# A change to a kernel

A Trainium2 kernel in Tile for eight cores. Each change is traced through the code before it is run; then its result is given, and at the end why.

## The inputs

From the reference program:

~~~python
kernel_name = 'mk_xattn_seq_d2_seqx_r4_a4f9e6'
~~~

The reference program's inputs, by name, type and shape, before any split over the cores:

~~~text
x: bfloat16 [2, 1024, 256]
ctx_1024: bfloat16 [2, 77, 256]
L0_xattn_Wq: bfloat16 [256, 256]
L0_xattn_bq: bfloat16 [256]
L0_xattn_Wk: bfloat16 [256, 256]
L0_xattn_bk: bfloat16 [256]
L0_xattn_Wv: bfloat16 [256, 256]
L0_xattn_bv: bfloat16 [256]
L1_xattn_sa_in_w: bfloat16 [768, 256]
L1_xattn_sa_in_b: bfloat16 [768]
L1_xattn_sa_out_w: bfloat16 [256, 256]
L1_xattn_sa_out_b: bfloat16 [256]
L1_xattn_ln1_g: bfloat16 [256]
L1_xattn_ln1_b: bfloat16 [256]
L1_xattn_cq_w: bfloat16 [256, 256]
L1_xattn_cq_b: bfloat16 [256]
L1_xattn_ck_w: bfloat16 [256, 256]
L1_xattn_ck_b: bfloat16 [256]
L1_xattn_cv_w: bfloat16 [256, 256]
L1_xattn_cv_b: bfloat16 [256]
L1_xattn_co_w: bfloat16 [256, 256]
L1_xattn_co_b: bfloat16 [256]
L1_xattn_ln2_g: bfloat16 [256]
L1_xattn_ln2_b: bfloat16 [256]
L1_xattn_w1: bfloat16 [1024, 256]
L1_xattn_b1: bfloat16 [1024]
L1_xattn_w2: bfloat16 [256, 1024]
L1_xattn_b2: bfloat16 [256]
L1_xattn_ln3_g: bfloat16 [256]
L1_xattn_ln3_b: bfloat16 [256]
~~~

## The kernel

This version passes the check below.

~~~python
import functools
from concourse import mybir, bass
from concourse.masks import make_identity
from concourse.libnrt import (
    TRN2_NUM_CORES_PER_NODE,
    PhysicalAddress,
    get_dma_mask_from_physical,
    logical_to_physical_core_id,
)
from concourse.kernels.custom_comms.operand import DstId, remote_transfer
F32 = mybir.dt.float32
BF = mybir.dt.bfloat16
I32 = mybir.dt.int32
AF = mybir.ActivationFunctionType
ALU = mybir.AluOpType
AX = mybir.AxisListType
EN = mybir.EngineType
NODE = TRN2_NUM_CORES_PER_NODE
KC = 77
EPS = 1e-5
BIG = 1e30
def input_shard_spec():
    return {
        "x": ("core_a", ("core_b", "hbm"), None),
        "ctx_1024": ("core_a", None, None),
    }
@functools.cache
def exchange_plan(node_id_4):
    phys_of = [logical_to_physical_core_id(lg, node_id_4, trn_type="TRN2") for lg in range(NODE)]
    progs = {}
    for lg, ps in enumerate(phys_of):
        chip = lg - lg % 8
        rank = lg % 8
        taken, writes = 0, []
        for x in (1, 2, 3):
            pd = phys_of[chip + (rank ^ x)]
            free = get_dma_mask_from_physical(ps, pd) & ~taken
            mine = [e for e in range(16) if free >> e & 1][:5]
            assert len(mine) == 5
            engines = sum(1 << e for e in mine)
            taken |= engines
            writes.append((x - 1, pd, engines))
        progs[ps] = writes
    return progs
def kernel(tc, ins, outs):
    nc = tc.nc
    with (
        tc.sbuf_pool(name="cst", bufs=1) as cst,
        tc.sbuf_pool(name="pp", bufs=4) as pp,
        tc.sbuf_pool(name="sm", bufs=2) as sm,
        tc.psum_pool(name="psS", bufs=2) as psS,
        tc.psum_pool(name="psO", bufs=2) as psO,
        tc.psum_pool(name="psM", bufs=2) as psM,
    ):
        xrk = cst.tile([128, 2, 3, 256], BF, name="xrk")
        xrv = cst.tile([128, 2, 3, 272], BF, name="xrv")
        every = cst.tile([128, 2, 8, 256], BF, name="every")
        with tc.collective(replica_groups=[list(range(8))], shared_outs=[xrk[:], xrv[:], every[:]], sems=6) as cc:
            body(tc, nc, ins, outs, cst, pp, sm, psS, psO, psM, xrk, xrv, every, cc)
def body(tc, nc, ins, outs, cst, pp, sm, psS, psO, psM, xrk, xrv, every, cc):
    L0 = lambda n: ins["L0_xattn_" + n]
    L1 = lambda n: ins["L1_xattn_" + n]
    mtile = lambda shape, dt, nm: psM.tile(shape, dt, name=nm, tag="M")
    s2tile = lambda shape, dt, nm: psS.tile(shape, dt, name=nm, tag="S")
    omk = lambda shape, dt, nm: psO.tile(shape, dt, name=nm, tag="O")
    otile = lambda: psO.tile([128, 16, 17], F32, name="O", tag="O")
    U32 = mybir.dt.uint32
    row1 = lambda ap: ap.rearrange("(o n) -> o n", o=1)
    two = lambda ap: ap.rearrange("(a b) -> a b", b=128)
    sab = L1("sa_in_b")
    x_sb = cst.tile([128, 2, 256], BF, name="x_sb")
    wq_n = cst.tile([128, 2, 256], BF, name="wq_n")
    ctx_sb = cst.tile([KC, 256], BF, name="ctx_sb")
    wk_n = cst.tile([128, 2, 256], BF, name="wk_n")
    wv = cst.tile([128, 2, 256], BF, name="wv")
    vA_ = cst.tile([4, 128], BF, name="vecsA")
    vL_ = cst.tile([8, 128], BF, name="vecsL")
    vB_ = cst.tile([14, 128], BF, name="vecsB")
    bvB = cst.tile([KC, 256], BF, name="bvB")
    nc.sync.dma_start(out=x_sb[:], in_=ins["x"][0].rearrange("(t p) d -> p t d", p=128))
    nc.scalar.dma_start(out=wq_n[:], in_=L0("Wq").rearrange("(c p) o -> p c o", p=128))
    nc.sync.dma_start(out=vA_[0:2, :], in_=two(L0("bq")))
    nc.sync.dma_start(out=vA_[2:4, :], in_=two(L0("bk")))
    nc.scalar.dma_start(out=ctx_sb[:], in_=ins["ctx_1024"][0])
    nc.sync.dma_start(out=wk_n[:], in_=L0("Wk").rearrange("(c p) o -> p c o", p=128))
    nc.sync.dma_start(out=wv[:], in_=L0("Wv").rearrange("(c p) o -> p c o", p=128))
    def load_nat(name, a, d, eng):
        t = cst.tile([128, a, d], BF, name=name + "_n")
        eng.dma_start(out=t[:], in_=L1(name).rearrange("(a p) d -> p a d", p=128))
        return t
    sa_n = load_nat("sa_in_w", 6, 256, nc.sync)
    ck_n = load_nat("ck_w", 2, 256, nc.sync)
    so_n = load_nat("sa_out_w", 2, 256, nc.sync)
    cq_n = load_nat("cq_w", 2, 256, nc.sync)
    cv_n = load_nat("cv_w", 2, 256, nc.sync)
    co_n = load_nat("co_w", 2, 256, nc.sync)
    w1_n = load_nat("w1", 8, 256, nc.sync)
    w2_n = load_nat("w2", 2, 1024, nc.sync)
    b1r = cst.tile([4, 2, 128], BF, name="b1r")
    for i, ap in enumerate((L1("cq_b"), L1("ck_b"), sab[512:768], L1("ln2_g"), L1("ln2_b"), L1("ln3_g"), L1("ln3_b"))):
        nc.sync.dma_start(out=vB_[2 * i:2 * i + 2, :], in_=two(ap))
    biasB = cst.tile([128, 4, 256], BF, name="biasB")
    for r, n in enumerate(("sa_out_b", "cv_b", "co_b", "b2")):
        nc.sync.dma_start(out=biasB[:, r, :], in_=row1(L1(n)).to_broadcast([128, 256]))
    nc.sync.dma_start(out=b1r[:], in_=L1("b1").rearrange("(f k m) -> k f m", f=2, k=4))
    sel4 = cst.tile([4, 4, 128], BF, name="sel4")
    zf = cst.tile([128, 512], BF, name="zf")
    nc.vector.memset(zf[:].bitcast(U32), 0)
    dum = cst.tile([1, 1], F32, name="dum")
    nc.vector.memset(dum[:], 0.0)
    ident = cst.tile([128, 128], BF, name="ident")
    make_identity(nc, ident[:])
    nident = cst.tile([128, 128], BF, name="nident")
    wqM = cst.tile([128, 2, 2, 2, 128], BF, name="wqM")
    saT = cst.tile([128, 2, 768], BF, name="saT")
    cqT = cst.tile([128, 2, 256], BF, name="cqT")
    nc.vector.memset(wqM[:].bitcast(U32), 0)
    ones_c = cst.tile([128, 1], BF, name="ones_c")
    nc.vector.memset(ones_c[:], 1.0)
    vA0 = cst.tile([KC, 16, 17], BF, name="vA0")
    nc.vector.memset(vA0[:, :, 16:17], 1.0)
    kvk = [cst.tile([128, 256], BF, name=f"kvk{t}") for t in range(2)]
    kvv = [cst.tile([128, 272], BF, name=f"kvv{t}") for t in range(2)]
    kT_v = lambda ap: ap.rearrange("p (h n) -> p h n", h=2)
    vA_v = lambda ap: ap.rearrange("p (h e) -> p h e", e=17)
    for t in range(2):
        nc.vector.memset(vA_v(kvv[t][:])[:, :, 16:17], 1.0)
    vA1 = cst.tile([KC, 16, 17], BF, name="vA1")
    nc.vector.memset(vA1[:, :, 16:17], 1.0)
    neghalf = cst.tile([128, 1], F32, name="neghalf")
    ebase = cst.tile([128, 1], F32, name="ebase")
    nc.vector.memset(neghalf[:], -0.5)
    nc.vector.memset(ebase[:], 1.2840254166877414)
    nc.gpsimd.dma_start(out=bvB[:], in_=row1(L0("bv")).to_broadcast([KC, 256]))
    nc.gpsimd.dma_start(out=vL_[4:6, :], in_=two(L1("ln1_g")))
    nc.gpsimd.dma_start(out=vL_[6:8, :], in_=two(L1("ln1_b")))
    nc.gpsimd.dma_start(out=vL_[0:4, :], in_=two(sab[0:512]))
    unpad = lambda ap: ap.rearrange("p (h e) -> p h e", e=16)
    par = lambda ap, e: ap.rearrange("p a (j e d) -> p a j e d", e=2, d=16)[:, :, :, e, :]
    with tc.manual_schedule(engines={EN.PE, EN.Activation, EN.DVE}):
        def fill(mk, n, w=512):
            f = mk([128, 512], F32, "fill")
            for _ in range(n):
                nc.tensor.matmul(f[:, 0:w], lhsT=zf[:, 0:128], rhs=zf[:, 0:w], start=True, stop=True)
        fill(mtile, 4)
        fill(mtile, 1, 256)
        nc.scalar.activation(dum[:], dum[:], AF.Exp)
        mE = cst.tile([128, 2], F32, name="mE")
        m8 = cst.tile([128, 8], F32, name="m8")
        nc.vector.reduce_sum(mE[:], ident[:].rearrange("p (j e d) -> p e j d", e=2, d=16), axis=AX.XY)
        xT = cst.tile([128, 2, 2, 128], BF, name="xT")
        px = mtile([128, 2, 2, 128], BF, "px")
        for t in range(2):
            for c in range(2):
                nc.tensor.transpose(px[:, t, c, :], x_sb[:, t, c * 128:(c + 1) * 128], ident[:])
        nc.vector.tensor_copy(xT[:], px[:])
        for e in range(2):
            (nc.vector.tensor_copy if e else nc.scalar.copy)(
                par(wqM[:, :, :, e, :].rearrange("p c h n -> p (c h) n"), e),
                par(wq_n[:].rearrange("p c (h n) -> p (c h) n", h=2), e))
        fill(mtile, 1)
        pvec = omk([128, 4], BF, "pvec")
        nc.tensor.transpose(pvec[:], vA_[:], ident[0:4, 0:4])
        colA = cst.tile([128, 2, 2], F32, name="colA")
        nc.vector.tensor_copy(colA[:].rearrange("p a b -> p (a b)"), pvec[:])
        colQ = cst.tile([128, 2, 2], F32, name="colQ")
        nc.vector.tensor_tensor(out=colQ[:], in0=colA[:, 0].unsqueeze(2).to_broadcast([128, 2, 2]),
                                in1=mE[:].unsqueeze(1).to_broadcast([128, 2, 2]), op=ALU.mult)
        def qproj(ps, t, hf):
            for e in range(2):
                for c in range(2):
                    nc.tensor.matmul(ps[:, e, :], lhsT=wqM[:, c, hf, e, :], rhs=xT[:, t, c, :], start=(c == 0), stop=(c == 1))
        def addcol(out, ps, cols, act):
            n = out.shape[1]
            if act:
                for g in range(n):
                    nc.scalar.activation(out[:, g, :], ps[:, g, :], AF.Identity, bias=cols[:, g:g + 1])
            else:
                nc.vector.tensor_tensor(out=out, in0=ps, in1=cols.unsqueeze(2).to_broadcast([128, n, out.shape[2]]), op=ALU.add)
        qT0 = [cst.tile([128, 2, 2, 128], BF, name=f"qT0_{t}") for t in range(2)]
        kT0 = cst.tile([128, 2, KC], BF, name="kT0")
        pqs = [[mk([128, 2, 128], F32, "pq") for mk in (s2tile, omk)] for t in range(2)]
        ctxT = cst.tile([128, 2, KC], BF, name="ctxT")
        qproj(pqs[0][0], 0, 0)
        addcol(qT0[0][:, 0], pqs[0][0][:], colQ[:, 0], False)
        pc = mtile([128, 2, 128], BF, "pc")
        for c in range(2):
            nc.tensor.transpose(pc[:, c, 0:KC], ctx_sb[:, c * 128:(c + 1) * 128], ident[0:KC, 0:KC])
        nc.scalar.copy(ctxT[:], pc[:, :, 0:KC])
        qproj(pqs[0][1], 0, 1)
        addcol(qT0[0][:, 1], pqs[0][1][:], colQ[:, 1], True)
        pk = mtile([128, 2, KC], F32, "pk")
        for hf in range(2):
            for c in range(2):
                nc.tensor.matmul(pk[:, hf, :], lhsT=wk_n[:, c, hf * 128:(hf + 1) * 128], rhs=ctxT[:, c, :], start=(c == 0), stop=(c == 1))
        addcol(kT0[:], pk[:], colA[:, 1], False)
        for hf in range(2):
            qproj(pqs[1][hf], 1, hf)
        def scores(S, np_, kT, q, jp):
            for hf in range(2):
                for b in range(2):
                    c0 = b * 512 + hf * 256
                    r = slice(64 * jp + 32 * b, 64 * jp + 32 * b + 32)
                    nc.tensor.matmul(S[0:np_, c0:c0 + 256], lhsT=kT[r, hf, :],
                                     rhs=q[r, hf, :, :].rearrange("p e n -> p (e n)"),
                                     start=True, stop=True, tile_position=(64 * jp + 32 * b, 0))
        def pvmm(O, Pm, np_, vA, jp, start, last):
            for hf in range(2):
                for b in range(2):
                    for e in range(2):
                        h = 8 * hf + 4 * jp + 2 * b + e
                        c0 = b * 512 + hf * 256 + e * 128
                        nc.tensor.matmul(O[:, h, :], lhsT=Pm[0:np_, c0:c0 + 128], rhs=vA[:, h, :],
                                         start=start, stop=start or (last and hf + b + e == 3))
        def expu(S, np_):
            Pm = pp.tile([128, 1024], BF, name="Pm")
            nc.scalar.activation(Pm[0:np_, :], S[0:np_, :], AF.Exp, scale=0.25)
            return Pm
        def step(gen, n=1):
            for _ in range(n):
                if next(gen, "end") == "end":
                    return False
            return True
        ckT = cst.tile([128, 2, 256], BF, name="ckT")
        cvT = cst.tile([128, 2, 256], BF, name="cvT")
        soT = cst.tile([128, 2, 256], BF, name="soT")
        coT = cst.tile([128, 2, 256], BF, name="coT")
        w1T = cst.tile([128, 2, 1024], BF, name="w1T")
        w2T = cst.tile([128, 8, 256], BF, name="w2T")
        colL = cst.tile([128, 8], F32, name="colL")
        bd = cst.tile([128, 2, 8, KC], BF, name="bd")
        colB = cst.tile([128, 14], F32, name="colB")
        colBb = cst.tile([128, 14], BF, name="colBb")
        kT1 = cst.tile([128, 2, KC], BF, name="kT1")
        cbB = biasB[:, 2:4, :]
        x1 = cst.tile([128, 2, 256], F32, name="x1")
        def evac(out, in_, act):
            (nc.scalar.copy if act else nc.vector.tensor_copy)(out, in_)
        def prep_sa():
            for c in range(2):
                pt = mtile([128, 6, 128], BF, "pt")
                for o in range(6):
                    nc.tensor.transpose(pt[:, o, :], sa_n[:, o, c * 128:(c + 1) * 128], ident[:])
                evac(saT[:, c, :], pt[:].rearrange("p a n -> p (a n)"), True)
                yield
            pvl = s2tile([128, 8], BF, "pvl")
            nc.tensor.transpose(pvl[:], vL_[:], ident[0:8, 0:8])
            nc.vector.tensor_copy(colL[:], pvl[:])
            yield
        def wT(nat, na, nd, out, act, mk=mtile):
            k = max(1, 4 // na)
            for c0 in range(0, nd, k):
                kk = min(k, nd - c0)
                pt = mk([128, kk, na, 128], BF, "pt")
                for c in range(kk):
                    for o in range(na):
                        nc.tensor.transpose(pt[:, c, o, :], nat[:, o, (c0 + c) * 128:(c0 + c + 1) * 128], ident[:])
                evac(out[:, c0:c0 + kk, :], pt[:].rearrange("p c a n -> p c (a n)"), act)
                yield
        def prep_a():
            pvb = mtile([128, 14], BF, "pvecB")
            nc.tensor.transpose(pvb[:], vB_[:], ident[0:14, 0:14])
            nc.vector.tensor_copy(colB[:], pvb[:])
            nc.vector.tensor_copy(colBb[:], pvb[:])
            yield
            pk1 = mtile([128, 2, KC], F32, "pk1")
            for hf in range(2):
                for c in range(2):
                    nc.tensor.matmul(pk1[:, hf, :], lhsT=ckT[:, c, hf * 128:(hf + 1) * 128], rhs=ctxT[:, c, :], start=(c == 0), stop=(c == 1))
            nc.vector.tensor_tensor(out=kT1[:], in0=pk1[:], in1=colB[:, 2:4].unsqueeze(2).to_broadcast([128, 2, KC]), op=ALU.add)
            for hf in range(2):
                nc.gpsimd.tensor_tensor(out=bd[:, hf], in0=kT1[:, hf, :].unsqueeze(1).to_broadcast([128, 8, KC]),
                                        in1=m8[:].unsqueeze(2).to_broadcast([128, 8, KC]), op=ALU.mult)
            yield
            pb = mtile([128, 256], F32, "prso")
            for c in range(2):
                nc.tensor.matmul(pb[:], lhsT=colBb[:, 4 + c:5 + c].to_broadcast([128, 128]), rhs=soT[:, c, :], start=(c == 0), stop=(c == 1))
            rsoB = cst.tile([128, 256], F32, name="rsoB")
            nc.vector.tensor_tensor(out=rsoB[:], in0=pb[:], in1=biasB[:, 0, :], op=ALU.add)
            for t in range(2):
                nc.gpsimd.tensor_tensor(out=x1[:, t, :], in0=x1[:, t, :], in1=rsoB[:], op=ALU.add)
            yield
        def prep_b():
            pv1 = mtile([KC, 256], F32, "pv1")
            for c in range(2):
                nc.tensor.matmul(pv1[:], lhsT=ctxT[:, c, :], rhs=cvT[:, c, :], start=(c == 0), stop=(c == 1))
            nc.vector.tensor_tensor(out=vA1[:, :, 0:16], in0=unpad(pv1[:]), in1=unpad(biasB[0:KC, 1, :]), op=ALU.add)
            yield
        def prep_w():
            for c in range(2):
                for o0 in range(0, 8, 4):
                    pt = mtile([128, 4, 128], BF, "pt")
                    for o in range(4):
                        nc.tensor.transpose(pt[:, o, :], w1_n[:, o0 + o, c * 128:(c + 1) * 128], ident[:])
                    nc.vector.tensor_copy(w1T[:, c, o0 * 128:(o0 + 4) * 128], pt[:].rearrange("p a n -> p (a n)"))
                    yield
            yield from wT(w2_n, 2, 8, w2T, False)
        def prep_all():
            yield from wT(co_n, 2, 2, coT, False)
            yield from prep_a()
            yield from prep_b()
            yield from prep_w()
        prep = prep_all()
        O0 = [otile() for t in range(2)]
        LU = [(t, jp) for t in range(2) for jp in range(2)]
        Ss, Ps = {}, {}
        psa = prep_sa()
        def l0_S(i):
            t, jp = LU[i]
            Ss[i] = s2tile([128, 1024], F32, "S")
            scores(Ss[i], KC, kT0, qT0[t], jp)
        def l0_PV(i):
            t, jp = LU[i]
            pvmm(O0[t], Ps[i], KC, vA0, jp, True, False)
        l0_S(0)
        l0_S(1)
        Ps[0] = expu(Ss[0], KC)
        Ps[1] = expu(Ss[1], KC)
        for hf in range(2):
            addcol(qT0[1][:, hf], pqs[1][hf][:], colQ[:, hf], False)
        pv = mtile([KC, 256], F32, "pv")
        for c in range(2):
            nc.tensor.matmul(pv[:], lhsT=ctxT[:, c, :], rhs=wv[:, c, :], start=(c == 0), stop=(c == 1))
        nc.vector.tensor_tensor(out=vA0[:, :, 0:16], in0=unpad(pv[:]), in1=unpad(bvB[:]), op=ALU.add)
        nc.vector.reduce_sum(m8[:], ident[:].rearrange("p (j d) -> p j d", j=8), axis=AX.X)
        nc.vector.tensor_copy(sel4[:], ident[0:4, 0:4].unsqueeze(2).to_broadcast([4, 4, 128]))
        nc.vector.tensor_scalar(nident[:], ident[:], -1.0, None, op0=ALU.mult)
        l0_S(2)
        Ps[2] = expu(Ss[2], KC)
        l0_PV(0)
        l0_PV(1)
        l0_S(3)
        Ps[3] = expu(Ss[3], KC)
        step(psa, 2)
        l0_PV(2)
        step(wT(ck_n, 2, 2, ckT, True))
        same = exchange_plan(0) == exchange_plan(1)
        def recip(O, out):
            nc.vector.reciprocal(out, O[:, :, 16])
        def normalize(O, rc, out_ap):
            nc.vector.tensor_tensor(out=out_ap, in0=O[:, :, 0:16],
                                    in1=rc.unsqueeze(2).to_broadcast([128, 16, 16]), op=ALU.mult)
        def flag_a(sums):
            mx = sm.tile([128, 1], F32, name="mx")
            nc.vector.tensor_reduce(mx[:], sums, axis=AX.X, op=ALU.max)
            ind = sm.tile([128, 1], BF, name="ind")
            nc.vector.tensor_scalar(ind[:], mx[:], BIG, None, op0=ALU.is_gt)
            return ind
        def flag_b(ind, nm, mk=mtile):
            pf = mk([1, 1], F32, "pf")
            nc.tensor.matmul(pf[:], lhsT=ind[:], rhs=ones_c[:], start=True, stop=True)
            fl = cst.tile([1, 1], I32, name="fl_" + nm)
            nc.vector.tensor_copy(fl[:], pf[:])
            return fl
        def flag(sums, nm):
            return flag_b(flag_a(sums), nm)
        def load_flag(fl):
            return nc.values_load(fl[:], engines=[EN.PE, EN.DVE, EN.Pool, EN.SP, EN.Activation])
        def slow_attention(qsel, kTl, vAl, att):
            nk = len(kTl)
            kk = kTl[0].shape[2]
            halves = [range(k0, min(k0 + 4, nk)) for k0 in range(0, nk, 4)]
            for hf in range(2):
                with tc.For_i(0, 8, 1) as i8:
                    qs = sm.tile([128, 128], BF, name="sl_q")
                    qsel(qs, hf, i8)
                    Sl = []
                    m = sm.tile([128, 2], F32, name="sl_m")
                    for i, ks in enumerate(halves):
                        S = mtile([128, len(ks), kk], F32, "Sslow")
                        Sl.append(S)
                        for k in ks:
                            nc.tensor.matmul(S[:, k - ks[0], :], lhsT=qs[:], rhs=kTl[k][:, hf, :], start=True, stop=True)
                        nc.vector.tensor_reduce(m[:, i:i + 1], S[:], axis=AX.XY, op=ALU.max)
                    if len(halves) == 2:
                        nc.vector.tensor_tensor(out=m[:, 0:1], in0=m[:, 0:1], in1=m[:, 1:2], op=ALU.max)
                    d = sm.tile([128, nk, kk], F32, name="sl_d", tag="sl_d")
                    for i, ks in enumerate(halves):
                        nc.vector.tensor_scalar(d[:, ks[0]:ks[-1] + 1], Sl[i][:], m[:, 0:1], None, op0=ALU.subtract)
                    df = d[:].rearrange("p a b -> p (a b)")
                    Pq = sm.tile([128, nk, kk], BF, name="sl_p", tag="sl_p")
                    nc.gpsimd.tensor_tensor(out=Pq[:].rearrange("p a b -> p (a b)"), in0=ebase[:].to_broadcast([128, nk * kk]), in1=df, op=ALU.pow)
                    pt = mtile([128, nk, 128], BF, "sl_t")
                    for k in range(nk):
                        nc.tensor.transpose(pt[0:kk, k, :], Pq[:, k, :], ident[:])
                    PT = sm.tile([128, nk, 128], BF, name="sl_pt", tag="sl_pt")
                    nc.vector.tensor_copy(PT[0:kk], pt[0:kk])
                    po = mtile([128, 17], F32, "sl_o")
                    head = lambda ap: ap[:, bass.ds(8 * hf + i8, 1), :].rearrange("p f d -> p (f d)")
                    for k in range(nk):
                        nc.tensor.matmul(po[:], lhsT=PT[0:kk, k, :], rhs=head(vAl[k]), start=(k == 0), stop=(k == nk - 1))
                    rc = sm.tile([128, 1], F32, name="sl_rc")
                    nc.vector.reciprocal(rc[:], po[:, 16:17])
                    nc.vector.tensor_scalar(head(att[:]), po[:, 0:16], rc[:], None, op0=ALU.mult)
        def ln_bn(xin):
            st = sm.tile([128, 6], F32, name="st")
            nc.vector.bn_stats(st[:], xin)
            return st
        def ln_stats(xin):
            return ln_fin(ln_bn(xin))
        def ln_fin(st, ag=None, rs=None):
            if ag is None:
                ag = sm.tile([128, 2], F32, name="ag")
                rs = sm.tile([128, 1], F32, name="rs")
            nc.vector.bn_aggr(ag[:], st[:])
            ve = sm.tile([128, 1], F32, name="ve")
            nc.vector.tensor_scalar(ve[:], ag[:, 1:2], EPS, None, op0=ALU.add)
            nc.gpsimd.tensor_tensor(out=rs[:], in0=ve[:], in1=neghalf[:], op=ALU.pow)
            return ag, rs
        def ln_apply(xin, ag, rs):
            xh = sm.tile([128, 256], BF, name="xh")
            for c in range(2):
                cs = slice(c * 128, c * 128 + 128)
                nc.vector.tensor_scalar(xh[:, cs], xin[:, cs], ag[:, 0:1], rs[:], op0=ALU.subtract, op1=ALU.mult)
            return xh
        def ln_transpose(mk, xh, gcol, bcol, outT, act_half, act_all=False):
            pts = [mk([128, 128], BF, "ptl") for c in range(2)] if act_half else [mk([128, 2, 128], BF, "ptl")]
            for c in range(2):
                nc.tensor.transpose(pts[c][:] if act_half else pts[0][:, c, :], xh[:, c * 128:(c + 1) * 128], ident[:])
            for c in range(2):
                src = pts[c][:] if act_half else pts[0][:, c, :]
                if act_all or (c == 0 and act_half):
                    nc.scalar.activation(outT[:, c, :], src, AF.Identity, bias=bcol[:, c:c + 1], scale=gcol[:, c:c + 1])
                else:
                    nc.vector.tensor_scalar(outT[:, c, :], src, gcol[:, c:c + 1], bcol[:, c:c + 1], op0=ALU.mult, op1=ALU.add)
        xn1 = [cst.tile([128, 2, 128], BF, name=f"xn1_{t}") for t in range(2)]
        qb = [cst.tile([128, 2, 128], BF, name=f"qb_{t}") for t in range(2)]
        qM = [cst.tile([128, 2, 8, 128], BF, name=f"qM_{t}") for t in range(2)]
        rcs = cst.tile([128, 2, 2, 16], F32, name="rcs0")
        atts = [cst.tile([128, 16, 16], F32, name=f"att0_{t}") for t in range(2)]
        def l0_lt(t, xh, mk):
            for c in range(2):
                pt = mk([128, 128], BF, "ptl")
                nc.tensor.transpose(pt[:], xh[:, c * 128:(c + 1) * 128], ident[:])
                if c == 0 and t == 0:
                    nc.scalar.activation(xn1[t][:, c, :], pt[:], AF.Identity, bias=colL[:, 6 + c:7 + c], scale=colL[:, 4 + c:5 + c])
                else:
                    nc.vector.tensor_scalar(xn1[t][:, c, :], pt[:], colL[:, 4 + c:5 + c], colL[:, 6 + c:7 + c], op0=ALU.mult, op1=ALU.add)
        def add_x1(t):
            nc.vector.tensor_tensor(out=x1[:, t, :], in0=atts[t][:].rearrange("p h d -> p (h d)"), in1=x_sb[:, t, :], op=ALU.add)
        def l0_ind(t):
            nc.vector.tensor_copy(rcs[:, t, 1], O0[t][:, :, 16])
            return flag_a(rcs[:, t].rearrange("p a h -> p (a h)"))
        def l0_if(t, fl, ag, rs):
            rv = load_flag(fl)
            with tc.If(rv > 0):
                qa = sm.tile([128, 2, 128], BF, name="sl_qa")
                nc.vector.tensor_tensor(out=qa[:], in0=qT0[t][:, :, 0, :], in1=qT0[t][:, :, 1, :], op=ALU.add)
                slow_attention(lambda qs, hf, i8: nc.vector.tensor_scalar(qs[:], qa[:, hf, :], m8[:, bass.ds(i8, 1)], None, op0=ALU.mult),
                               [kT0[:]], [vA0[:]], atts[t])
                add_x1(t)
                ln_fin(ln_bn(x1[:, t, :]), ag, rs)
        recip(O0[0], rcs[:, 0, 0])
        normalize(O0[0], rcs[:, 0, 0], atts[0][:])
        ind0 = l0_ind(0)
        add_x1(0)
        st0 = ln_bn(x1[:, 0, :])
        l0_PV(3)
        fl0 = flag_b(ind0, "l0a", s2tile)
        ln0 = ln_fin(st0)
        step(psa)
        l0_if(0, fl0, *ln0)
        xh0 = ln_apply(x1[:, 0, :], *ln0)
        recip(O0[1], rcs[:, 1, 0])
        l0_lt(0, xh0, s2tile)
        normalize(O0[1], rcs[:, 1, 0], atts[1][:])
        ind1 = l0_ind(1)
        add_x1(1)
        st1 = ln_bn(x1[:, 1, :])
        def send(t, src, dst, sem):
            for arm in tc.SwitchCoreId([EN.Pool], n=NODE if same else 4 * NODE):
                trs = []
                for slot, pd, eng in exchange_plan(arm.node_id_4 & 1)[arm.pa.phys]:
                    pa = PhysicalAddress.from_phys(pd)
                    trs.append(remote_transfer(
                        dst_ids=[DstId(rid=pa.rid, pnc=pa.pnc)], dma_engine_mask=eng, remote_sem=sem.sem,
                        src=src[:], dst=dst[:, t, slot, :]))
                cc.remote_dma_fused(trs)
            cc.wait_inc(sem, 15, acquire=[dst[:, t]])
        class QKV:
            def __init__(self, t):
                self.t = t
                self.src = lambda c: xn1[t][:, c, :]
            def k(self):
                self.psk = mtile([128, 2, 128], F32, "pk")
                for hf in range(2):
                    for c in range(2):
                        nc.tensor.matmul(self.psk[:, hf, :], lhsT=saT[:, c, 256 + hf * 128:256 + (hf + 1) * 128], rhs=self.src(c), start=(c == 0), stop=(c == 1))
                addcol(kT_v(kvk[self.t][:]), self.psk[:], colL[:, 2:4], self.t == 0)
                send(self.t, kvk[self.t], xrk, cc.sems[self.t])
            def q(self):
                t = self.t
                psq = (mtile if t else s2tile)([128, 2, 128], F32, "pq")
                for hf in range(2):
                    for c in range(2):
                        nc.tensor.matmul(psq[:, hf, :], lhsT=saT[:, c, hf * 128:(hf + 1) * 128], rhs=self.src(c), start=(c == 0), stop=(c == 1))
                addcol(qb[t][:], psq[:], colL[:, 0:2], False)
            def qx(self, hf, nv):
                t = self.t
                for i in range(8):
                    if i < nv:
                        nc.vector.tensor_scalar(qM[t][:, hf, i, :], qb[t][:, hf, :], m8[:, i:i + 1], None, op0=ALU.mult)
                    else:
                        nc.scalar.mul(qM[t][:, hf, i, :], qb[t][:, hf, :], m8[:, i:i + 1])
            def v(self):
                psv = mtile([128, 256], F32, "pv")
                for c in range(2):
                    nc.tensor.matmul(psv[:], lhsT=self.src(c), rhs=saT[:, c, 512:768], start=(c == 0), stop=(c == 1))
                evac(vA_v(kvv[self.t][:])[:, :, 0:16], unpad(psv[:]), False)
            def send_v(self):
                send(self.t, kvv[self.t], xrv, cc.sems[2 + self.t])
        O1 = [None, None]
        def zero_O(t):
            O1[t] = otile()
            nc.tensor.matmul(O1[t][:].rearrange("p h d -> p (h d)"), lhsT=zf[:, 0:128], rhs=zf[:, 0:272], start=True, stop=False)
        p0 = QKV(0)
        p0.k()
        ln1 = ln_fin(st1)
        p0.v()
        p0.q()
        fl1 = flag_b(ind1, "l0b", s2tile)
        p0.qx(0, 5)
        l0_if(1, fl1, *ln1)
        p0.send_v()
        xh1 = ln_apply(x1[:, 1, :], *ln1)
        step(wT(cv_n, 2, 2, cvT, False))
        step(wT(so_n, 2, 2, soT, False))
        step(wT(cq_n, 2, 2, cqT, True, omk))
        kTs = [kT_v(kvk[t][:]) for t in range(2)] + [kT_v(xrk[:, t, s, :]) for t in range(2) for s in range(3)]
        vAs = [vA_v(kvv[t][:]) for t in range(2)] + [vA_v(xrv[:, t, s, :]) for t in range(2) for s in range(3)]
        x2 = cst.tile([128, 2, 256], F32, name="x2")
        x3 = cst.tile([128, 2, 256], F32, name="x3")
        x2b = cst.tile([128, 2, 256], F32, name="x2b")
        x3b = cst.tile([128, 2, 256], F32, name="x3b")
        xn2 = [cst.tile([128, 2, 128], BF, name=f"xn2_{t}") for t in range(2)]
        q2 = [cst.tile([128, 2, 128], BF, name=f"q2_{t}") for t in range(2)]
        xn3 = [cst.tile([128, 2, 128], BF, name=f"xn3_{t}") for t in range(2)]
        yo = [cst.tile([128, 256], BF, name=f"yo_{t}") for t in range(2)]
        def outproj(mk, att, wTt, xin, xout, nf=0):
            af = att[:].rearrange("p h d -> p (h d)")
            pt = mk([128, 2, 128], BF, "pto")
            for c in range(2):
                nc.tensor.transpose(pt[:, c, :], af[:, c * 128:(c + 1) * 128], ident[:])
            aT = sm.tile([128, 2, 128], BF, name="aT")
            nc.vector.tensor_copy(aT[:], pt[:])
            yield
            py = mk([128, 256], F32, "py")
            for c in range(2):
                nc.tensor.matmul(py[:], lhsT=aT[:, c, :], rhs=wTt[:, c, :], start=(c == 0), stop=(c == 1))
            nc.vector.tensor_tensor(out=xout, in0=py[:], in1=xin, op=ALU.add)
        def tail(mk, t, att, wTt, xin, xout, xoutb, bias, lc, outT, ind, arm, fine):
            split = t == 1
            op = outproj(mk, att, wTt, xin, xout)
            next(op)
            if ind is not None:
                ind = flag_a(ind())
            yield
            if ind is not None and t == 0:
                fl = flag_b(ind, f"tail_{t}", mk)
            for _ in op:
                pass
            if fine:
                yield
            st = ln_bn(xout)
            if ind is not None and t == 1:
                fl = flag_b(ind, f"tail_{t}", s2tile)
            if fine:
                yield
            ag, rs = ln_fin(st)
            nc.gpsimd.tensor_tensor(out=xoutb, in0=xout, in1=bias, op=ALU.add)
            if ind is not None:
                yield
                rv = load_flag(fl)
                with tc.If(rv > 0):
                    arm(att)
                    for _ in outproj(mtile, att, wTt, xin, xout):
                        pass
                    ln_fin(ln_bn(xout), ag, rs)
                    nc.gpsimd.tensor_tensor(out=xoutb, in0=xout, in1=bias, op=ALU.add)
                if t:
                    yield
            else:
                yield
            xh = ln_apply(xout, ag, rs)
            yield
            if ind is not None and t == 0:
                fill(mk, 1)
                yield
            ln_transpose(mk, xh, colB[:, lc:lc + 2], colB[:, lc + 2:lc + 4], outT, split)
            yield
        def sa_tail(mk, t, att, ind, arm):
            yield from tail(mk, t, att, soT, x1[:, t, :], x2[:, t, :], x2b[:, t, :], cbB[:, 0], 6, xn2[t], ind, arm, False)
        def ca_tail(mk, t, att):
            yield from tail(mk, t, att, coT, x2b[:, t, :], x3[:, t, :], x3b[:, t, :], cbB[:, 1], 10, xn3[t], None, None, t == 0)
        def attend(O):
            sums = sm.tile([128, 2, 16], F32, name="sums")
            recip(O, sums[:, 0])
            att = sm.tile([128, 16, 16], BF, name="attb")
            normalize(O, sums[:, 0], att[:])
            return att, sums
        def post(t, hooks=None):
            hook = lambda n: hooks[n]() if hooks else None
            mk = mtile
            att, sums = attend(O1[t])
            def ind():
                nc.vector.tensor_copy(sums[:, 1], O1[t][:, :, 16])
                return sums[:].rearrange("p a h -> p (a h)")
            yield
            def arm(att):
                slow_attention(lambda qs, hf, i8: nc.vector.tensor_copy(qs[:], qM[t][:, hf, bass.ds(i8, 1), :].rearrange("p j n -> p (j n)")),
                               kTs, vAs, att)
            yield from sa_tail(mk, t, att, ind, arm)
            pss = [mk([128, 128], F32, "pq2") for _ in range(2)]
            for hf in range(2):
                for c in range(2):
                    nc.tensor.matmul(pss[hf][:], lhsT=cqT[:, c, hf * 128:(hf + 1) * 128], rhs=xn2[t][:, c, :], start=(c == 0), stop=(c == 1))
            for hf in range(2):
                if t and hf:
                    nc.scalar.activation(q2[t][:, hf, :], pss[hf][:], AF.Identity, bias=colB[:, hf:hf + 1])
                else:
                    nc.vector.tensor_scalar(q2[t][:, hf, :], pss[hf][:], colB[:, hf:hf + 1], None, op0=ALU.add)
            yield
            O2 = otile()
            S2, T2, P2, m2 = {}, {}, {}, {}
            def sc(q):
                if t == 0:
                    S2[q] = mk([128, 4 * KC], F32, "S2")[:]
                elif q < 2:
                    S2[q] = mk([128, 4 * KC], F32, "S2")[:]
                elif q == 2:
                    pair = s2tile([128, 2, 512], F32, "S2")
                    S2[q], S2[q + 1] = pair[:, 0, 0:4 * KC], pair[:, 1, 0:4 * KC]
                nc.tensor.matmul(S2[q], lhsT=q2[t][:, q // 2, :],
                                 rhs=bd[:, q // 2, 4 * (q % 2):4 * (q % 2) + 4].rearrange("p h k -> p (h k)"), start=True, stop=True)
            def mx(q):
                m2[q] = sm.tile([128, 4], BF, name=f"m2_{q}")
                nc.vector.tensor_reduce(m2[q][:], S2[q].rearrange("p (h k) -> p h k", h=4), axis=AX.X, op=ALU.max)
            def pre(q):
                T2[q] = (s2tile if t and q in (0, 3) else mk)([KC, 512], F32, "T2")
                for j in range(4):
                    nc.tensor.matmul(T2[q][:, j * 128:(j + 1) * 128], lhsT=bd[:, q // 2, 4 * (q % 2) + j, :], rhs=q2[t][:, q // 2, :], start=(j == 0), stop=False)
            def sT(q):
                for j in range(4):
                    nc.tensor.matmul(T2[q][:, j * 128:(j + 1) * 128], lhsT=m2[q][:, j:j + 1].to_broadcast([128, KC]), rhs=nident[:], start=False, stop=(j == 3))
            def ex(q):
                P2[q] = sm.tile([KC, 512], BF, name=f"P2_{q}")
                nc.scalar.activation(P2[q][:], T2[q][:], AF.Exp, scale=0.25)
            def pvh(q):
                for j in range(4):
                    h = 4 * q + j
                    nc.tensor.matmul(O2[:, h, :], lhsT=P2[q][:, j * 128:(j + 1) * 128], rhs=vA1[:, h, :], start=True, stop=True)
            if t == 0:
                for q in range(4):
                    if q == 0:
                        sc(0)
                        mx(0)
                        yield
                    else:
                        pvh(q - 1)
                    pre(q)
                    sT(q)
                    if q < 3:
                        sc(q + 1)
                        mx(q + 1)
                    yield
                    ex(q)
                    yield
                pvh(3)
                yield
            else:
                for q in range(4):
                    sc(q)
                pre(0)
                for q in range(4):
                    mx(q)
                hook(2)
                sT(0)
                ex(0)
                for q in range(1, 4):
                    pre(q)
                    sT(q)
                    ex(q)
                hook(0)
                for q in range(4):
                    pvh(q)
                nc.scalar.activation(dum[:], dum[:], AF.Gelu)
                hook(1)
            att, _ = attend(O2)
            yield
            yield from ca_tail(omk if t else mk, t, att)
        hT = [cst.tile([128, 8, 128], BF, name=f"hT_{t}") for t in range(2)]
        def ffn0(phs):
            for f2 in range(2):
                nc.tensor.matmul(phs[f2], lhsT=b1r[:, f2, :], rhs=sel4[:].rearrange("p a n -> p (a n)"), start=True, stop=False)
            return phs
        def ffn1(t, phs, f2):
            for c in range(2):
                for f in range(4 * f2, 4 * f2 + 4):
                    nc.tensor.matmul(phs[f // 4][:, (f % 4) * 128:(f % 4 + 1) * 128], lhsT=w1T[:, c, f * 128:(f + 1) * 128], rhs=xn3[t][:, c, :], start=False, stop=(c == 1 and f % 4 == 3))
        def ffn2(t, phs):
            for f0, n in ((0, 4), (4, 2), (6, 2)) if t else ((0, 4), (4, 4)):
                c0 = (f0 % 4) * 128
                nc.scalar.activation(hT[t][:, f0:f0 + n, :].rearrange("p a n -> p (a n)"), phs[f0 // 4][:, c0:c0 + 128 * n], AF.Gelu)
        def ffn3a(mk):
            return mk([128, 256], F32, "pyf")
        def ffn3b(t, py):
            for f in range(8):
                nc.tensor.matmul(py[:], lhsT=hT[t][:, f, :], rhs=w2T[:, f, :], start=(f == 0), stop=(f == 7))
        def ffn3c(t, py):
            nc.vector.tensor_tensor(out=yo[t][:], in0=py[:], in1=x3b[:, t, :], op=ALU.add)
            of = outs[0].rearrange("b s d -> (b s) d").rearrange("(r t p) d -> p t r d", t=2, p=128)
            cc.remote_dma_broadcast_einops(every[:, t], yo[t][:], remote_sem=cc.sems[4 + t], repeat="R p f -> S p R f")
            cc.wait_inc(cc.sems[4 + t], 16, acquire=[every[:, t]])
            nc.sync.dma_start(out=of[:, t], in_=every[:, t])
        U = [(t, k, hf) for t in range(2) for ks in ((0, 2, 3, 4), (1, 5, 6, 7)) for hf in range(2) for k in ks]
        def S_of(i):
            t, k, hf = U[i]
            S = s2tile([128, 1024], F32, "S")
            for b in range(2):
                nc.tensor.matmul(S[:, 512 * b:512 * b + 512], lhsT=kTs[k][:, hf, :],
                                 rhs=qM[t][:, hf, 4 * b:4 * b + 4, :].rearrange("p i n -> p (i n)"), start=True, stop=True)
            return S
        S = {0: S_of(0)}
        P = {}
        posts = []
        def do_pv(i):
            t, k, hf = U[i]
            Pm = P.pop(i)
            for a in range(8):
                h = 8 * hf + a
                nc.tensor.matmul(O1[t][:, h, :], lhsT=Pm[:, a * 128:(a + 1) * 128], rhs=vAs[k][:, h, :],
                                 start=False, stop=(i in (15, 31) and a == 7))
        p1 = QKV(1)
        pvn = 0
        for i in range(32):
            if i == 15:
                zero_O(1)
            if i + 1 < 32:
                S[i + 1] = S_of(i + 1)
            P[i] = expu(S.pop(i), 128)
            if i == 0:
                l0_lt(1, xh1, mtile)
                zero_O(0)
                p0.qx(1, 8)
            if i == 1:
                p1.k()
            if i == 2:
                p1.v()
                p1.send_v()
            if i == 3:
                p1.q()
            if i in (6, 7):
                p1.qx(i - 6, 8)
            while pvn < (i if i > 6 else i - 1):
                do_pv(pvn)
                pvn += 1
                if pvn == 16:
                    q0 = post(0)
            if pvn >= 16:
                step(q0)
            elif i > 1:
                step(prep)
        while step(prep):
            pass
        fill(s2tile, 1)
        do_pv(31)
        ph = {}
        def ffn_a():
            pt = s2tile([128, 2, 512], F32, "ph")
            while step(q0):
                pass
            ph[0] = ffn0([pt[:, 0, :], pt[:, 1, :]])
        def ffn_b():
            ffn1(0, ph[0], 0)
            ffn1(0, ph[0], 1)
            ffn2(0, ph[0])
        p1 = post(1, (ffn_a, ffn_b, lambda: step(q0)))
        step(p1)
        step(q0, 2)
        fill(s2tile, 2)
        step(p1)
        fill(s2tile, 1)
        step(q0)
        step(p1)
        fill(s2tile, 3)
        step(p1)
        step(p1)
        step(q0)
        fill(s2tile, 1)
        step(p1)
        step(q0)
        step(p1)
        step(q0)
        fill(s2tile, 1)
        step(p1)
        step(p1)
        step(p1)
        py0 = ffn3a(s2tile)
        ffn3b(0, py0)
        ph1 = ffn0([mtile([128, 512], F32, "ph")[:] for _ in range(2)])
        fill(s2tile, 2)
        ffn3c(0, py0)
        while step(p1):
            pass
        ffn1(1, ph1, 0)
        ffn1(1, ph1, 1)
        ffn2(1, ph1)
        py1 = ffn3a(s2tile)
        ffn3b(1, py1)
        ffn3c(1, py1)
~~~

## The check

Each version is built for the chip and then run in the instruction-level simulator with its race detector on. The run must end, and the outputs must be finite and agree with the reference within bounds. A version can fail by a data race, a semaphore race, a deadlock, NaN or inf, wrong values, a read of memory that it has not written, or a refusal by the build. The simulator fills memory that was never written with NaN and refuses most reads of bytes that still belong to an earlier tile. Tile gives a tile its slot at its first write; tiles of one tag take their slots in the order in which the code first writes them, while other ready work may be reordered; a deadlock over slots is found when the kernel is built.

## Change 1, to the kernel above

~~~diff
--- before.py
+++ after.py
@@ -247,7 +247,7 @@
             nc.tensor.transpose(pvl[:], vL_[:], ident[0:8, 0:8])
             nc.vector.tensor_copy(colL[:], pvl[:])
             yield
-        def wT(nat, na, nd, out, act, mk=mtile):
+        def wT(nat, na, nd, out, act, mk=mtile, late=False):
             k = max(1, 4 // na)
             for c0 in range(0, nd, k):
                 kk = min(k, nd - c0)
@@ -255,6 +255,8 @@
                 for c in range(kk):
                     for o in range(na):
                         nc.tensor.transpose(pt[:, c, o, :], nat[:, o, (c0 + c) * 128:(c0 + c + 1) * 128], ident[:])
+                if late:
+                    yield
                 evac(out[:, c0:c0 + kk, :], pt[:].rearrange("p c a n -> p c (a n)"), act)
                 yield
         def prep_a():
@@ -296,6 +298,7 @@
                     yield
             yield from wT(w2_n, 2, 8, w2T, False)
         def prep_all():
+            yield from wT(cq_n, 2, 2, cqT, False)
             yield from wT(co_n, 2, 2, coT, False)
             yield from prep_a()
             yield from prep_b()
@@ -333,7 +336,6 @@
         Ps[3] = expu(Ss[3], KC)
         step(psa, 2)
         l0_PV(2)
-        step(wT(ck_n, 2, 2, ckT, True))
         same = exchange_plan(0) == exchange_plan(1)
         def recip(O, out):
             nc.vector.reciprocal(out, O[:, :, 16])
@@ -409,9 +411,7 @@
             return ag, rs
         def ln_apply(xin, ag, rs):
             xh = sm.tile([128, 256], BF, name="xh")
-            for c in range(2):
-                cs = slice(c * 128, c * 128 + 128)
-                nc.vector.tensor_scalar(xh[:, cs], xin[:, cs], ag[:, 0:1], rs[:], op0=ALU.subtract, op1=ALU.mult)
+            nc.vector.tensor_scalar(xh[:], xin, ag[:, 0:1], rs[:], op0=ALU.subtract, op1=ALU.mult)
             return xh
         def ln_transpose(mk, xh, gcol, bcol, outT, act_half, act_all=False):
             pts = [mk([128, 128], BF, "ptl") for c in range(2)] if act_half else [mk([128, 2, 128], BF, "ptl")]
@@ -419,7 +419,7 @@
                 nc.tensor.transpose(pts[c][:] if act_half else pts[0][:, c, :], xh[:, c * 128:(c + 1) * 128], ident[:])
             for c in range(2):
                 src = pts[c][:] if act_half else pts[0][:, c, :]
-                if act_all or (c == 0 and act_half):
+                if act_all or (c == 1 and act_half):
                     nc.scalar.activation(outT[:, c, :], src, AF.Identity, bias=bcol[:, c:c + 1], scale=gcol[:, c:c + 1])
                 else:
                     nc.vector.tensor_scalar(outT[:, c, :], src, gcol[:, c:c + 1], bcol[:, c:c + 1], op0=ALU.mult, op1=ALU.add)
@@ -432,15 +432,12 @@
             for c in range(2):
                 pt = mk([128, 128], BF, "ptl")
                 nc.tensor.transpose(pt[:], xh[:, c * 128:(c + 1) * 128], ident[:])
-                if c == 0 and t == 0:
+                if c == 1 and t == 0:
                     nc.scalar.activation(xn1[t][:, c, :], pt[:], AF.Identity, bias=colL[:, 6 + c:7 + c], scale=colL[:, 4 + c:5 + c])
                 else:
                     nc.vector.tensor_scalar(xn1[t][:, c, :], pt[:], colL[:, 4 + c:5 + c], colL[:, 6 + c:7 + c], op0=ALU.mult, op1=ALU.add)
         def add_x1(t):
             nc.vector.tensor_tensor(out=x1[:, t, :], in0=atts[t][:].rearrange("p h d -> p (h d)"), in1=x_sb[:, t, :], op=ALU.add)
-        def l0_ind(t):
-            nc.vector.tensor_copy(rcs[:, t, 1], O0[t][:, :, 16])
-            return flag_a(rcs[:, t].rearrange("p a h -> p (a h)"))
         def l0_if(t, fl, ag, rs):
             rv = load_flag(fl)
             with tc.If(rv > 0):
@@ -450,22 +447,38 @@
                                [kT0[:]], [vA0[:]], atts[t])
                 add_x1(t)
                 ln_fin(ln_bn(x1[:, t, :]), ag, rs)
-        recip(O0[0], rcs[:, 0, 0])
+        def flag_mx(sums):
+            mx = sm.tile([128, 1], F32, name="mx")
+            nc.vector.tensor_reduce(mx[:], sums, axis=AX.X, op=ALU.max)
+            return mx
+        def flag_ind(mx):
+            ind = sm.tile([128, 1], BF, name="ind")
+            nc.vector.tensor_scalar(ind[:], mx[:], BIG, None, op0=ALU.is_gt)
+            return ind
+        def l0_sum(t):
+            recip(O0[t], rcs[:, t, 0])
+            nc.vector.tensor_copy(rcs[:, t, 1], O0[t][:, :, 16])
+        rfl = lambda t: rcs[:, t].rearrange("p a h -> p (a h)")
+        l0_sum(0)
         normalize(O0[0], rcs[:, 0, 0], atts[0][:])
-        ind0 = l0_ind(0)
+        mx0 = flag_mx(rfl(0))
         add_x1(0)
+        ind0 = flag_ind(mx0)
         st0 = ln_bn(x1[:, 0, :])
-        l0_PV(3)
         fl0 = flag_b(ind0, "l0a", s2tile)
         ln0 = ln_fin(st0)
+        l0_PV(3)
+        l0_if(0, fl0, *ln0)
+        step(wT(ck_n, 2, 2, ckT, True))
         step(psa)
-        l0_if(0, fl0, *ln0)
         xh0 = ln_apply(x1[:, 0, :], *ln0)
-        recip(O0[1], rcs[:, 1, 0])
+        l0_sum(1)
         l0_lt(0, xh0, s2tile)
+        fill(mtile, 2)
         normalize(O0[1], rcs[:, 1, 0], atts[1][:])
-        ind1 = l0_ind(1)
+        mx1 = flag_mx(rfl(1))
         add_x1(1)
+        ind1 = flag_ind(mx1)
         st1 = ln_bn(x1[:, 1, :])
         def send(t, src, dst, sem):
             for arm in tc.SwitchCoreId([EN.Pool], n=NODE if same else 4 * NODE):
@@ -517,15 +530,18 @@
         p0.k()
         ln1 = ln_fin(st1)
         p0.v()
+        fl1 = flag_b(ind1, "l0b", s2tile)
         p0.q()
-        fl1 = flag_b(ind1, "l0b", s2tile)
+        g1 = wT(cv_n, 2, 2, cvT, False, omk, True)
+        g2 = wT(so_n, 2, 2, soT, False, omk, True)
+        step(g1)
+        step(g2)
         p0.qx(0, 5)
         l0_if(1, fl1, *ln1)
         p0.send_v()
         xh1 = ln_apply(x1[:, 1, :], *ln1)
-        step(wT(cv_n, 2, 2, cvT, False))
-        step(wT(so_n, 2, 2, soT, False))
-        step(wT(cq_n, 2, 2, cqT, True, omk))
+        step(g1)
+        step(g2)
         kTs = [kT_v(kvk[t][:]) for t in range(2)] + [kT_v(xrk[:, t, s, :]) for t in range(2) for s in range(3)]
         vAs = [vA_v(kvv[t][:]) for t in range(2)] + [vA_v(xrv[:, t, s, :]) for t in range(2) for s in range(3)]
         x2 = cst.tile([128, 2, 256], F32, name="x2")
@@ -553,17 +569,13 @@
             op = outproj(mk, att, wTt, xin, xout)
             next(op)
             if ind is not None:
-                ind = flag_a(ind())
-            yield
-            if ind is not None and t == 0:
-                fl = flag_b(ind, f"tail_{t}", mk)
+                fl = flag_b(ind, f"tail_{t}", s2tile if t else mk)
+            yield
             for _ in op:
                 pass
             if fine:
                 yield
             st = ln_bn(xout)
-            if ind is not None and t == 1:
-                fl = flag_b(ind, f"tail_{t}", s2tile)
             if fine:
                 yield
             ag, rs = ln_fin(st)
@@ -592,19 +604,18 @@
             yield from tail(mk, t, att, soT, x1[:, t, :], x2[:, t, :], x2b[:, t, :], cbB[:, 0], 6, xn2[t], ind, arm, False)
         def ca_tail(mk, t, att):
             yield from tail(mk, t, att, coT, x2b[:, t, :], x3[:, t, :], x3b[:, t, :], cbB[:, 1], 10, xn3[t], None, None, t == 0)
-        def attend(O):
+        def attend(O, flag=False):
             sums = sm.tile([128, 2, 16], F32, name="sums")
             recip(O, sums[:, 0])
+            if flag:
+                nc.vector.tensor_copy(sums[:, 1], O[:, :, 16])
             att = sm.tile([128, 16, 16], BF, name="attb")
             normalize(O, sums[:, 0], att[:])
-            return att, sums
+            return att, flag_ind(flag_mx(sums[:].rearrange("p a h -> p (a h)"))) if flag else None
         def post(t, hooks=None):
             hook = lambda n: hooks[n]() if hooks else None
             mk = mtile
-            att, sums = attend(O1[t])
-            def ind():
-                nc.vector.tensor_copy(sums[:, 1], O1[t][:, :, 16])
-                return sums[:].rearrange("p a h -> p (a h)")
+            att, ind = attend(O1[t], True)
             yield
             def arm(att):
                 slow_attention(lambda qs, hf, i8: nc.vector.tensor_copy(qs[:], qM[t][:, hf, bass.ds(i8, 1), :].rearrange("p j n -> p (j n)")),
@@ -782,7 +793,7 @@
         fill(s2tile, 1)
         step(q0)
         step(p1)
-        fill(s2tile, 3)
+        fill(s2tile, 4)
         step(p1)
         step(p1)
         step(q0)
~~~

### Trace

1. The diff hunk by hunk.
 - `wT` gains `late`, a yield between its transposes and its `evac`.
 - `prep_all` starts with the `cqT` transposes (tag M, DVE evacuation).
 - The `ckT` step leaves its place after `l0_PV(2)`.
 - `ln_apply` becomes one 256-wide `tensor_scalar`.
 - `ln_transpose` and `l0_lt` give ACT the half c=1 instead of c=0.
 - `l0_ind` goes; `flag_mx`, `flag_ind`, `l0_sum`, `rfl` come. `l0_PV(3)`, `l0_if(0)`, `ckT` and `step(psa)` are reordered, and `fill(mtile, 2)` is added.
 - `flag_b(..."l0b")` moves before `p0.q()`. `cvT` and `soT` are split into `g1`, `g2` on tag O. The early `cqT` step goes.
 - `tail` calls `flag_b` at once after `next(op)`. `attend` builds the flag itself, and `ind()` goes.
 - One fill grows from 3 to 4 matmuls.

2. `late` in `wT`. For `cv_n`, na=2, nd=2 gives k=2, so there is one trip with kk=2. Step one of `g1` does four transposes and stops; step two does `evac`. Both `step(g1)` and `step(g2)` occur twice, so `cvT` and `soT` are written in full. The `pt` is [128,2,2,128] BF, 1024 bytes, half a bank.

3. Do `g1`/`g2` deadlock on tag O, two slots? Order of first writes: pvec, two `pq`, `O0[0]`, `O0[1]`, g1's pt, g2's pt, `O1[0]`, `O1[1]`, O2 of unit 0, O2 of unit 1, then pto, py and two ptl of unit 1's `ca_tail`. g1's pt needs `O0[0]` released: its last readers are `l0_sum(0)` and `normalize(O0[0]...)`, far earlier. g2's pt needs `O0[1]`: its last reader is `normalize(O0[1]...)`, before `p0.k()`. `zero_O(0)` at i=0 needs g1's pt, whose DVE `evac` stands before the loop; `zero_O(1)` at i=15 needs g2's. No release lies behind a write that waits for it.

4. Both pts stay live across `l0_if(1, ...)`. Its slow branch takes `mtile` tiles only, tag M, and `po` is also M. The branch cannot ask for an O slot, so it cannot wait on the held pts. Tile orders the DVE reads after the PE writes.

5. Is `cqT` ready for its readers? It is read in `post` by the `pss` matmuls. Prep steps: cq 1, co 1, prep_a 3, prep_b 1, w1 4, w2 4 (nd=8, k=2), total 14. `elif i > 1` steps prep at i=2 through 15, because `pvn` reaches 16 at i=16. That is 14 steps, cq at i=2 and the last w2 piece at i=15. `post(0)` is made at i=16. The second prep_a step (i=5) needs `ckT`, the third (i=6) needs `soT`, prep_b (i=7) needs `cvT`; all precede the loop. The GpSimd add to `x1` at i=6 follows `xh1`'s read and both conditional branches in program order, as Tile tracks.

6. `ckT` moved after `l0_if(0)`: its pt takes an M slot and is evacuated on ACT immediately. The following `fill(mtile, 2)` writes one [128,512] F32 tile, exactly a bank, with no reader. Earlier M tiles are read at once: the two `prep_sa` pts by ACT before the flag. `p0.k` and `p0.v` then find free slots.

7. `colL`: `step(psa)` is the third step and writes `colL` from `pvl`. Its first read is `l0_lt(0, ...)`, printed after. The branch in `l0_if(0)`, now ahead of it, reads `qT0`, `m8`, `kT0`, `vA0`, `x_sb`, not `colL`. That closes the moved read.

8. Order around `l0_PV(3)`. LU is (0,0),(0,1),(1,0),(1,1), so `O0[0]` needs only PV 0 and 1, done before `l0_sum(0)`. PE then runs the flag matmul, waiting for `ind0` on DVE; DVE needs nothing from PV 3 up to there. `l0_sum(1)` follows `l0_PV(3)`. Tag S sees S2, S3, pf, pvl, ptl, ptl: pf needs S2, released by `expu(Ss[2])`; pvl needs S3, released by `expu(Ss[3])`. Neither waits for later work.

9. `rcs` bytes: `l0_sum` writes `rcs[:, t, 0]` by reciprocal and `rcs[:, t, 1]` by copy, 16 values each; `rfl(t)` reads 32. Both halves are written before `flag_mx`, so no NaN fill is read.

10. `ln_apply`: out [128,256] BF, in [128,256] F32 in SBUF, scalars `ag[:, 0:1]` and `rs[:]`, both F32. The Trainium skill's Vector pages require two [P,1] scalars of one instruction to share a dtype, which holds. The values are those of the two halves.

11. ACT taking c=1: `pts[c]` or `pt` are separate tiles, each padded to its own bank, so DVE on c=0 and ACT on c=1 touch different banks. The skill's PSUM page makes access by two engines at once to the same bank and quadrant an error; separate tiles close that.

12. Flag before `p0.q`: tag S goes ptl, ptl, pf, pq, then S[0], S[1]. pf's reader is the DVE copy issued with it; pq's reader is `addcol` just after. S[0] and S[1] need exactly those two. `ind1` is produced on DVE before `p0.k`, so PE's wait ends.

13. `attend(O, True)`: `sums[:, 1]` is copied before the reduce; with `flag=False` it is neither written nor read. It returns a tile or None; the conditional expression covers only the second tuple element. `post` passes `ind` through `sa_tail` to `tail`, where `flag_b` reads `ind[:]`. The `ind` tag has two slots: ind0, ind1, unit 0, unit 1; each is consumed before its slot is taken again. Removing `ind()` shortens the hold on `O1[t]`.

14. `tail` yields: `next(op)`, flag, `yield`, rest of `op`. The number of yields is unchanged, so the hand-written `step` sequence keeps its alignment. For t=0, M goes pto, pf, py; py needs pto, read by the `aT` copy already issued. For t=1, pf is in S between fills that have no readers, and its copy follows at once, well before `pair` and `ph`. So the long-lived S tiles meet no new neighbour that outlasts them.

15. Semaphores: `send`, `wait_inc` and the `cc.sems` indices are untouched. The fill of 4 rewrites one scratch tile on in-order PE.

16. Weighing: no fault followed from any step. The riskiest access is the pair of O-tag pts held open across `l0_if(1)`; `step(g1)` and `step(g2)` ahead of the loop, and thus ahead of `zero_O(0)`, close it. The forecast is that the version passes.

Verdict before the run: it passes the check (chance of passing: 90 in 100).

### Result

The version passed the check.

## Why change 1 passed

A near version deadlocked:

~~~text
concourse.bass_interp.DeadlockException: Deadlock detected!
Tile Sslow_703 (needed by I-685, BassTileConditionalBlock from kernel.py::443) is waiting for a slot of tag 'M' of pool 'psM' (bufs=2); all of that tag's slots are held by pt_660, pt_665.
If the tiles on a line above must be live at the same time, raise bufs= for their tag or give some of them another tag.
Core 0, ins I-888, InstTensorScalarPtr from kernel.py::414 deadlocked waiting for instruction I-753, InstBNStatsAggregate from kernel.py::407 to complete in instruction I-888
[cut]
~~~

From that version to this one:

~~~diff
--- before.py
+++ after.py
@@ -533,6 +533,6 @@
         fl1 = flag_b(ind1, "l0b", s2tile)
         p0.q()
-        g1 = wT(cv_n, 2, 2, cvT, False, late=True)
-        g2 = wT(so_n, 2, 2, soT, False, late=True)
+        g1 = wT(cv_n, 2, 2, cvT, False, omk, True)
+        g2 = wT(so_n, 2, 2, soT, False, omk, True)
         step(g1)
         step(g2)
~~~

The change opens `g1` and `g2` before `l0_if(1, fl1, *ln1)` and evacuates them only after `xh1`, so two PSUM tiles stay live across the conditional. Its body runs `slow_attention`, whose `Sslow`, `sl_t` and `sl_o` all come from `mtile`, tag M, with two slots. Tile schedules the body of a runtime `If` as one unit, so it needs its slots whether or not the flag fires.

The line that keeps this right is `g1 = wT(cv_n, 2, 2, cvT, False, omk, True)`, with its twin for `g2`: `omk` puts both tiles on tag O. Those slots are free, since the two `normalize` calls are the last readers of `O0[0]` and `O0[1]` and come earlier, and the branch never requests O. The next O tiles, from `zero_O`, are written inside the loop, after the second `step(g1)` and `step(g2)`.

The near version lacked `omk`. Its message says `Sslow_703`, needed by the conditional block, waits for tag 'M' while `pt_660` and `pt_665` hold all its slots; these are the `g1` and `g2` tiles, since every earlier `pt` of tag M is evacuated in the same step that writes it. Their release is the `evac` on DVE, written after the block under `tc.manual_schedule`, so it cannot come first. The rule, that a tag has only `bufs` slots, is in the code (`psM`, `bufs=2`) and the message.

The trace in hindsight. The forecast was right. Step 4 decided it: the slow branch takes only M tiles, so O tiles held across it cannot block it. Step 3 added that `zero_O` comes after both evacuations. Step 16 named this same pair as the riskiest access, but the lines it says close it, the second `step(g1)` and `step(g2)` ahead of the loop, stand in the near version too: they cover only `zero_O`, and it is tag O that keeps the conditional's slots free. The recounts agree: 14 prep steps at i=2 through 15, 1024 bytes for the `pt`, 32 values in `rfl(t)`, and in `tail` one yield between `next(op)` and the rest of `op`, as before the change. The pass settles that the moved flags, `ckT` and `cqT` meet no slot deadlock or stale read in this check. Nothing was run on a chip.

To carry over. When a change holds PSUM tiles open across a conditional, list the pool tags that the conditional's body needs and check that the held tiles leave slots free in each, even if the branch is never taken.
